# A change to a kernel

A Trainium2 kernel in raw Bass. Each change is traced through the code before it is run; then its result is given, and at the end why.

## The inputs

The reference program's inputs, by name, type and shape:

~~~text
x: float32 [64, 128, 256]
ctx_512: float32 [64, 128, 128]
fside_BxSxS_0: float32 [64, 128, 128]
L0_xattn_a_ln1_g: float32 [256]
L0_xattn_a_ln1_b: float32 [256]
L0_xattn_a_ln2_g: float32 [128]
L0_xattn_a_ln2_b: float32 [128]
L0_xattn_a_Wq: float32 [256, 256]
L0_xattn_a_bq: float32 [256]
L0_xattn_a_Wk: float32 [128, 256]
L0_xattn_a_bk: float32 [256]
L0_xattn_a_Wv: float32 [128, 256]
L0_xattn_a_bv: float32 [256]
L0_xattn_a_Wo: float32 [256, 256]
L0_xattn_a_bo: float32 [256]
L0_xattn_v_ln1_g: float32 [256]
L0_xattn_v_ln1_b: float32 [256]
L0_xattn_v_ln2_g: float32 [128]
L0_xattn_v_ln2_b: float32 [128]
L0_xattn_v_Wq: float32 [256, 256]
L0_xattn_v_bq: float32 [256]
L0_xattn_v_Wk: float32 [128, 256]
L0_xattn_v_bk: float32 [256]
L0_xattn_v_Wv: float32 [128, 256]
L0_xattn_v_bv: float32 [256]
L0_xattn_v_Wo: float32 [256, 256]
L0_xattn_v_bo: float32 [256]
L0_xattn_ln_g: float32 [256]
L0_xattn_ln_b: float32 [256]
L0_xattn_fc_W: float32 [256, 256]
L0_xattn_fc_b: float32 [256]
~~~

## The kernel

This version passes the check below. Parts that the changes do not touch are left out, as marked.

~~~python
import concourse.bass as bass
from concourse import mybir
from contextlib import ExitStack
FP32 = mybir.dt.float32
F32R = mybir.dt.float32r
ALU = mybir.AluOpType
ACT = mybir.ActivationFunctionType
AX = mybir.AxisListType
EPS = 1e-5
P = 128
WARM_UP = 16
RING = 4
def xattn_kernel(nc, x, ctx_in, fside, w_q, w_kv, w_o, fc_w, vector_cols, bias_rows, out):
    B, S, DT = x.shape
    E = w_q.shape[2]
    KT = DT // P
    KE = E // P
    PAIRS = B // 2
    SCALE = float(E) ** -0.5
    NORMS, BIASES = 8, 12
    LN1, LN2, LNF = (0, 3), (2, 5), 6
    BO, BFC = (0, 1), 2
# ... lines 23 to 27 left out
    with es:
        def sb(name, shape, dt=FP32):
            return es.enter_context(nc.sbuf_tensor(name, shape, dt))
        def pb(name):
            return es.enter_context(nc.psum_tensor(name, [P, 512], FP32))
        def sem(name):
            return es.enter_context(nc.semaphore(name))
        ident = sb("ident", [P, P])
        mean_dt = sb("mean_dt", [P, P])
# ... lines 37 to 51 left out
        first_exp = sb("first_exp", [P, 1])
# ... lines 53 to 63 left out
        f_hi = sb("f_hi", [P, KT, DT], F32R)
        f_lo = sb("f_lo", [P, KT, DT], F32R)
        x_all = sb("x_all", [P, PAIRS, 2, DT])
# ... lines 67 to 72 left out
        in_rstd = sb("in_rstd", [P, 2, 6])
        in_mean_rstd = sb("in_mean_rstd", [P, 2, 6])
        in_offset = sb("in_offset", [P, 2, 6])
        y_bn = sb("y_bn", [P, 2, 2, 6])
        y_mv = sb("y_mv", [P, 2, 2, 2])
        y_var_eps = sb("y_var_eps", [P, 2, 2])
        y_rstd = sb("y_rstd", [P, 2, 2])
        y_mean_rstd = sb("y_mean_rstd", [P, 2, 2])
        y_offset = sb("y_offset", [P, 2, 2])
        xn = sb("xn", [P, 2, 2, DT])
        xT_hi = [sb(f"xT_hi{s}", [P, KT, 2 * P], F32R) for s in range(2)]
        xT_lo = [sb(f"xT_lo{s}", [P, KT, 2 * P], F32R) for s in range(2)]
        cT = sb("cT", [P, 2, 2, 2, P])
        uT = sb("uT", [P, 2, 2, 2, P])
# ... lines 87 to 91 left out
        attnT = sb("attnT", [P, 2, 4, P])
        acT_hi = [sb(f"acT_hi{s}", [P, 4, P], F32R) for s in range(2)]
        acT_lo = [sb(f"acT_lo{s}", [P, 4, P], F32R) for s in range(2)]
        yn = sb("yn", [P, 2, 2, DT])
        yT_hi = [sb(f"yT_hi{s}", [P, KT, 2, P], F32R) for s in range(2)]
        yT_lo = [sb(f"yT_lo{s}", [P, KT, 2, P], F32R) for s in range(2)]
        result = sb("result", [P, 2, 2, DT])
        bank_xT, bank_cT, bank_s, bank_pT = pb("bank_xT"), pb("bank_cT"), pb("bank_s"), pb("bank_pT")
        bank_ac, bank_u, bank_y, bank_f = pb("bank_ac"), pb("bank_u"), pb("bank_y"), pb("bank_f")
        ident_made, consts_made, half_made = sem("ident_made"), sem("consts_made"), sem("half_made")
        cols_in, rows_in = sem("cols_in"), sem("rows_in")
        wq_in, wkv_in, wo_in, wf_in = sem("wq_in"), sem("wkv_in"), sem("wo_in"), sem("wf_in")
        diff_made, share_made = sem("diff_made"), sem("share_made")
        turn_q_made, turn_kv_made, added_q_made = sem("turn_q_made"), sem("turn_kv_made"), sem("added_q_made")
        q_turned, k_turned, v_turned = sem("q_turned"), sem("k_turned"), sem("v_turned")
        q2T_made, k2T_made, v2T_made = sem("q2T_made"), sem("k2T_made"), sem("v2T_made")
        f_scaled, f_means_made, f_folded = sem("f_scaled"), sem("f_means_made"), sem("f_folded")
        m_made, o_made = sem("m_made"), sem("o_made")
        hi_made, lo_made = sem("hi_made"), sem("lo_made")
        loaded = [sem(f"loaded{s}") for s in range(RING)]
        stored = [sem(f"stored{s}") for s in range(2)]
        in_bn_done, in_mv_done = sem("in_bn_done"), sem("in_mv_done")
        in_var_done, in_rstd_done = sem("in_var_done"), sem("in_rstd_done")
        in_prod_done, in_norm_ready = sem("in_prod_done"), sem("in_norm_ready")
        y_bn_done, y_mv_done = sem("y_bn_done"), sem("y_mv_done")
        y_var_done, y_rstd_done = sem("y_var_done"), sem("y_rstd_done")
        y_prod_done, y_norm_ready = sem("y_prod_done"), sem("y_norm_ready")
        xn_ready, cn_ready, yn_ready = sem("xn_ready"), sem("cn_ready"), sem("yn_ready")
        xT_done, cT_done, s_done, pT_done = sem("xT_done"), sem("cT_done"), sem("s_done"), sem("pT_done")
        ac_done, u_done, y_done, yT_done, f_done = (sem(n) for n in (
            "ac_done", "u_done", "y_done", "yT_done", "f_done"))
        xhi_ready, xlo_ready, cT_ready, uT_ready = (sem(n) for n in (
# ... lines 124 to 126 left out
        attnT_ready, achi_ready, aclo_ready = sem("attnT_ready"), sem("achi_ready"), sem("aclo_ready")
        y_ready, yhi_ready, ylo_ready, out_ready = (sem(n) for n in (
            "y_ready", "yhi_ready", "ylo_ready", "out_ready"))
        def is_pair(p):
            return not isinstance(p, int) or 0 <= p < PAIRS
        def wait_pairs(eng, semaphore, count):
            if not isinstance(count, int) or count > 0:
                eng.wait_ge(semaphore, count)
        def run_periods(eng, period, behind, ahead, skip=0, before={}):
            first = behind + skip
            rounds = (PAIRS - ahead - first) // RING
            after = first + rounds * RING
            for t in range(-ahead, first):
                before.get(t, lambda: None)()
                period(t, t)
            with eng.Fori(first, after - RING + 1, RING) as base:
                for j in range(RING):
                    period(base + j, first + j)
            for t in range(after, PAIRS + behind):
                period(t, t)
# ... lines 147 to 150 left out
        def bias_at(i, a, e):
            return (2 * i + a) * KE + e
        def yT_bank(p):
            if isinstance(p, int) and p >= PAIRS - 3:
                return (bank_xT, bank_cT, bank_xT)[p - (PAIRS - 3)]
            return bank_ac
        block = es.enter_context(nc.Block())
        @block.sync
        def _(sp):
            sp.dma_start(cols[:, :], vector_cols).then_inc(cols_in, 16)
            sp.dma_start(wq[:, :, :, :], w_q.rearrange("a (k p) e -> p a k e", p=P)).then_inc(wq_in, 16)
            def load(p, s):
                wait_pairs(sp, cn_ready, p - RING + 1)
                arrived = loaded[s % RING]
                sp.dma_start(x_all[:, bass.ds(p, 1), :, :], x_pairs[bass.ds(p, 1)].rearrange("p s b d -> s p b d")).then_inc(arrived, 16)
                sp.dma_start(raw[:, s % RING, 0, :, :], c_pairs[bass.ds(p, 1)].rearrange("p s b d -> s (p b) d")).then_inc(arrived, 16)
                sp.dma_start(raw[:, s % RING, 1, :, :], f_pairs[bass.ds(p, 1)].rearrange("p s b d -> s (p b) d")).then_inc(arrived, 16)
            def period(t, s):
                if is_pair(t - 4):
                    sp.wait_ge(out_ready, t - 4 + 1)
                    sp.dma_start(out_pairs[bass.ds(t - 4, 1)].rearrange("p s b d -> s (p b) d"),
                                 result[:, s % 2, :, :]).then_inc(stored[s % 2], 16)
                if is_pair(t + 5):
                    load(t + 5, s + 5)
            def load_wkv():
                sp.dma_start(wkv[:, :, :, :], w_kv.rearrange("a i p e -> p a i e")).then_inc(wkv_in, 16)
            def load_wo():
                sp.dma_start(rows[:, :, :], bias_rows).then_inc(rows_in, 16)
                sp.dma_start(wo[:, :, :, :], w_o.rearrange("a (k p) d -> p a k d", p=P)).then_inc(wo_in, 16)
            def load_wf():
                sp.dma_start(wf[:, :, :], fc_w.rearrange("(k p) d -> p k d", p=P)).then_inc(wf_in, 16)
            run_periods(sp, period, 4, 5, before={-4: load_wkv, -3: load_wo, -2: load_wf})
            for s in range(2):
                sp.wait_ge(stored[s], 16 * (PAIRS // 2))
        @block.gpsimd
        def _(pool):
            pool.memset(ident[:, :], 0.0).then_inc(ident_made, 1)
            pool.memset(eps[:, :], EPS)
            pool.memset(one[:, :], 1.0)
            pool.memset(minus_half[:, :], -0.5).then_inc(half_made, 1)
            pool.wait_ge(ident_made, 1)
            pool.affine_select(out=ident[:, :], in_=ident[:, :], compare_op=ALU.not_equal, fill=1.0,
                               base=0, pattern=[[-1, P]], channel_multiplier=1).then_inc(ident_made, 1)
            def norm_scalars(p, mv, mv_done, var_eps, var_done, rstd, rstd_done, prod, prod_done, offset, ready):
                pool.wait_ge(mv_done, p + 1)
                rows = var_eps.shape[1]
                pool.tensor_tensor(var_eps, mv[:, :, 1], eps[:, 0:rows], ALU.add).then_inc(var_done, 1)
                pool.wait_ge(var_done, p + 1)
                pool.tensor_tensor(rstd, var_eps, minus_half[:, 0:rows], ALU.pow).then_inc(rstd_done, 1)
                pool.wait_ge(rstd_done, p + 1)
                pool.tensor_tensor(prod, mv[:, :, 0], rstd, ALU.mult).then_inc(prod_done, 1)
                pool.wait_ge(prod_done, p + 1)
                pool.tensor_tensor(offset, one[:, 0:rows], prod, ALU.subtract).then_inc(ready, 1)
            pool.wait_ge(half_made, 1)
            def period(t, s):
                if is_pair(t + 2):
                    p, w = t + 2, s % 2
                    wait_pairs(pool, xn_ready, p - 1)
                    norm_scalars(p, in_mv[:, w], in_mv_done, in_var_eps[:, w], in_var_done, in_rstd[:, w],
                                 in_rstd_done, in_mean_rstd[:, w], in_prod_done, in_offset[:, w], in_norm_ready)
                    pool.wait_ge(in_norm_ready, p + 1)
                    wait_pairs(pool, ac_done, p - 3)
                if is_pair(t - 2):
                    w = s % 2
                    norm_scalars(t - 2, y_mv[:, w], y_mv_done, y_var_eps[:, w], y_var_done, y_rstd[:, w],
                                 y_rstd_done, y_mean_rstd[:, w], y_prod_done, y_offset[:, w], y_norm_ready)
                if is_pair(t + 2):
                    w, r = s % 2, (s + 2) % RING
                    for a in range(2):
                        for b in range(2):
                            i = 2 + 2 * a + b
                            last = pool.tensor_scalar(cn[:, r, a, b, :], raw[:, r, a, b, :], in_rstd[:, w, i:i + 1],
                                                      in_offset[:, w, i:i + 1], ALU.mult, ALU.add)
                    last.then_inc(cn_ready, 1)
                if is_pair(t):
                    w = s % 2
                    pool.wait_ge(inv_ready, t + 1)
                    wait_pairs(pool, pT_done, t - 1)
                    pool.tensor_tensor(attn[:, w], exps[:, w], inv_sum[:, w].unsqueeze(2).to_broadcast([P, 4, P]),
                                       ALU.mult).then_inc(attn_ready, 1)
            run_periods(pool, period, 2, 2)
        @block.scalar
        def _(act):
            def make_q2T():
                act.wait_ge(q_turned, 2)
                act.wait_ge(added_q_made, 1)
                for a in range(2):
                    for e in range(KE):
                        act.activation(q2T[:, a, e, :].rearrange("p (k n) -> p k n", k=KT), q_parts[a][e][:, :, 0:P],
                                       ACT.Identity, bias=added_q[:, a, e:e + 1]).then_inc(q2T_made, 1)
            def make_m_hi():
                act.wait_ge(m_made, 1)
                act.activation(flat(m_hi), bank_m[:, :], ACT.Copy, scale=SCALE).then_inc(hi_made, 1)
            def make_v2T():
                act.wait_ge(v_turned, 1)
                for a in range(2):
                    for e in range(KE):
                        at = (a * KE + e) * P
                        act.activation(v2T[:, a, e, :], bank_v[:, at:at + P], ACT.Identity,
                                       bias=bias_share[:, bias_at(2, a, e):bias_at(2, a, e) + 1]).then_inc(v2T_made, 1)
            def make_o_hi():
                act.wait_ge(o_made, 1)
                act.activation(flat(o_hi), bank_o[:, :], ACT.Copy).then_inc(hi_made, 1)
            def make_f_hi():
                act.wait_ge(f_folded, 1)
                act.activation(flat(f_hi), flat(f2), ACT.Copy).then_inc(hi_made, 1)
            def make_exps(t, w):
                act.wait_ge(max_ready, t + 1)
                wait_pairs(act, attn_ready, t - 1)
                for i in range(4):
                    last = act.activation(exps[:, w, i, :], bank_s[:, i * P:(i + 1) * P], ACT.Exp,
                                          bias=neg_max[:, w, i:i + 1], accum_out=exp_sum[:, w, i:i + 1])
                last.then_inc(exp_ready, 1)
            act.wait_ge(consts_made, 1)
            act.activation(first_exp[:, :], mean_dt[:, 0:1], ACT.Exp)
            def period(t, s):
                w, v = s % 2, (s + 1) % 2
                ramp = isinstance(t, int) and t < 3
                if is_pair(t - 3):
                    act.wait_ge(yT_done, t - 3 + 1)
                    act.activation(flat(yT_hi[v]), yT_bank(t - 3)[:, :], ACT.Copy).then_inc(yhi_ready, 1)
                if is_pair(t + 1):
                    act.wait_ge(xT_done, t + 1 + 1)
                    wait_pairs(act, u_done, t + 1 - 1)
                    act.activation(flat(xT_hi[v]), bank_xT[:, :], ACT.Copy).then_inc(xhi_ready, 1)
                if isinstance(t, int) and t == -1:
                    make_m_hi()
                if isinstance(t, int) and t == 1:
                    make_f_hi()
                if is_pair(t - 1):
                    act.wait_ge(pT_done, t - 1 + 1)
                    wait_pairs(act, ac_done, t - 1 - 1)
                    act.activation(flat(attnT[:, v]), bank_pT[:, :], ACT.Copy).then_inc(attnT_ready, 1)
                if is_pair(t + 1):
                    act.wait_ge(cT_done, t + 1 + 1)
                    wait_pairs(act, s_done, t + 1 - 1)
                    act.activation(flat(cT[:, v]), bank_cT[:, :], ACT.Copy).then_inc(cT_ready, 1)
                if is_pair(t) and ramp:
                    make_exps(t, w)
                if is_pair(t + 2):
                    act.wait_ge(in_norm_ready, t + 2 + 1)
                    wait_pairs(act, xT_done, t + 2 - 1)
                    for b in range(2):
                        last = act.activation(xn[:, w, b, :], x_all[:, bass.ds(t + 2, 1), b, :], ACT.Identity,
                                              bias=in_offset[:, w, b:b + 1], scale=in_rstd[:, w, b:b + 1])
                    last.then_inc(xn_ready, 1)
                if isinstance(t, int) and t == -1:
                    make_o_hi()
                if is_pair(t - 1):
                    act.wait_ge(ac_done, t - 1 + 1)
                    wait_pairs(act, y_done, t - 1 - 1)
                    act.activation(flat(acT_hi[v]), bank_ac[:, :], ACT.Copy).then_inc(achi_ready, 1)
                if is_pair(t) and not ramp:
                    make_exps(t, w)
                if is_pair(t + 1):
                    act.wait_ge(u_done, t + 1 + 1)
                    wait_pairs(act, s_done, t + 1 - 1)
                    act.activation(flat(uT[:, v]), bank_u[:, :], ACT.Copy).then_inc(uT_ready, 1)
                if is_pair(t - 2):
                    act.wait_ge(y_norm_ready, t - 2 + 1)
                    for b in range(2):
                        last = act.activation(yn[:, w, b, :], y[:, (s - 2) % RING, b, :], ACT.Identity,
                                              bias=y_offset[:, w, b:b + 1], scale=y_rstd[:, w, b:b + 1])
                    last.then_inc(yn_ready, 1)
            run_periods(act, period, 3, 2, before={-2: make_q2T, -1: make_v2T})
        @block.vector
        def _(dve):
            dve.memset(mean_dt[:, :], 1.0 / DT)
            dve.memset(mean_dc[:, :], 1.0 / P).then_inc(consts_made, 1)
            dve.wait_ge(cols_in, 16)
            dve.tensor_tensor(shift_less_gain[:, :], cols[:, NORMS:2 * NORMS], cols[:, 0:NORMS],
# ... lines 322 to 332 left out
            dve.tensor_scalar(bias_share[:, 0:2 * KE], bias_cols[:, 0:2 * KE], 1.0 / DT, None, ALU.mult)
            dve.tensor_scalar(bias_share[:, 2 * KE:], bias_cols[:, 2 * KE:], 1.0 / P, None, ALU.mult).then_inc(share_made, 1)
            dve.wait_ge(share_made, 1)
            for a in range(2):
# ... lines 337 to 355 left out
            def make_m_lo():
                dve.wait_ge(hi_made, 1)
                dve.scalar_tensor_tensor(flat(m_lo), bank_m[:, :], SCALE, flat(m_hi).bitcast(FP32),
                                         ALU.mult, ALU.subtract).then_inc(lo_made, 1)
            def scale_f():
                dve.wait_ge(wf_in, 16)
                for k in range(KT):
                    last = dve.tensor_scalar(scaled_f[:, k, :], wf[:, k, :],
                                             shift_less_gain[:, LNF + k:LNF + k + 1], None, ALU.mult)
                last.then_inc(f_scaled, 1)
            def fold_f():
                dve.wait_ge(f_means_made, 1)
                for k in range(KT):
                    last = dve.scalar_tensor_tensor(f2[:, k, :], wf[:, k, :], cols[:, LNF + k:LNF + k + 1],
                                                    bank_fm[:, 0:DT], ALU.mult, ALU.add)
                last.then_inc(f_folded, 1)
            def make_o_lo():
                dve.wait_ge(hi_made, 2)
                dve.tensor_tensor(flat(o_lo), bank_o[:, :], flat(o_hi).bitcast(FP32), ALU.subtract).then_inc(lo_made, 1)
            def make_f_lo():
                dve.wait_ge(hi_made, 3)
                dve.tensor_tensor(flat(f_lo), flat(f2), flat(f_hi).bitcast(FP32), ALU.subtract).then_inc(lo_made, 1)
            def aggregate_y(w):
                for b in range(2):
                    last = dve.bn_aggr(y_mv[:, w, b, :], y_bn[:, w, b, :])
                last.then_inc(y_mv_done, 1)
            def period(t, s):
                w, v, r = s % 2, (s + 1) % 2, s % RING
                last_y = isinstance(t, int) and t - 2 == PAIRS - 1
                if is_pair(t - 2):
                    dve.wait_ge(y_bn_done, t - 2 + 1)
                    wait_pairs(dve, y_norm_ready, t - 2 - 1)
                if last_y:
                    aggregate_y(w)
                if is_pair(t - 4):
                    p = t - 4
                    dve.wait_ge(f_done, p + 1)
                    wait_pairs(dve, stored[w], 8 * (p - w))
                    dve.tensor_tensor(flat(result[:, w]), bank_f[:, :], flat(y[:, r]), ALU.add).then_inc(out_ready, 1)
                if is_pair(t - 2) and not last_y:
                    aggregate_y(w)
                if is_pair(t - 3):
                    dve.wait_ge(yhi_ready, t - 3 + 1)
                    dve.tensor_tensor(flat(yT_lo[v]), yT_bank(t - 3)[:, :], flat(yT_hi[v]).bitcast(FP32),
                                      ALU.subtract).then_inc(ylo_ready, 1)
                if is_pair(t + 1):
                    dve.wait_ge(xhi_ready, t + 1 + 1)
                    dve.tensor_tensor(flat(xT_lo[v]), bank_xT[:, :], flat(xT_hi[v]).bitcast(FP32),
                                      ALU.subtract).then_inc(xlo_ready, 1)
                if isinstance(t, int) and t == -1:
                    make_m_lo()
# ... lines 407 to 410 left out
                if is_pair(t):
                    dve.wait_ge(s_done, t + 1)
                    wait_pairs(dve, exp_ready, t - 1)
                    dve.tensor_reduce(neg_max[:, w], bank_s[:, :].rearrange("p (i k) -> p i k", i=4), AX.X, ALU.max,
                                      negate=True).then_inc(max_ready, 1)
                if is_pair(t + 3):
                    dve.wait_ge(loaded[(s + 3) % RING], 12 * (t + 3 - (s + 3) % RING) + 48)
                    for b in range(2):
                        dve.bn_stats(in_bn[:, v, b, :], x_all[:, bass.ds(t + 3, 1), b, :])
                if is_pair(t - 1):
                    dve.wait_ge(achi_ready, t - 1 + 1)
                    dve.tensor_tensor(flat(acT_lo[v]), bank_ac[:, :], flat(acT_hi[v]).bitcast(FP32),
                                      ALU.subtract).then_inc(aclo_ready, 1)
                if is_pair(t + 3):
                    for i in range(4):
                        last = dve.bn_stats(in_bn[:, v, 2 + i, :], raw[:, (s + 3) % RING, i // 2, i % 2, :])
                    last.then_inc(in_bn_done, 1)
                    wait_pairs(dve, in_norm_ready, t + 3 - 1)
                    dve.wait_ge(in_bn_done, t + 3 + 1)
                if is_pair(t):
# ... lines 431 to 433 left out
                if is_pair(t + 3):
                    for i in range(6):
                        last = dve.bn_aggr(in_mv[:, v, i, :], in_bn[:, v, i, :])
                    last.then_inc(in_mv_done, 1)
                if is_pair(t - 1):
                    p = t - 1
                    dve.wait_ge(y_done, p + 1)
                    dve.tensor_tensor(y[:, (s - 1) % RING], bank_y[:, :].rearrange("p (b d) -> p b d", b=2),
                                      x_all[:, bass.ds(p, 1), :, :].rearrange("p o b d -> p (o b) d"),
                                      ALU.add).then_inc(y_ready, 1)
                    dve.wait_ge(y_ready, p + 1)
                    for b in range(2):
                        last = dve.bn_stats(y_bn[:, v, b, :], y[:, (s - 1) % RING, b, :])
                    last.then_inc(y_bn_done, 1)
            run_periods(dve, period, 4, 3, skip=2, before={-2: make_added_q_k2T, 0: scale_f, 1: fold_f})
        @block.tensor
        def _(pe):
            pe.wait_ge(ident_made, 2)
            for _ in range(WARM_UP):
                pe.transpose(bank_f[:, 0:P], ident[:, :], ident[:, :])
            pe.wait_ge(turn_q_made, 1)
            pe.wait_ge(wq_in, 16)
            for a in range(2):
# ... lines 457 to 460 left out
                last.then_inc(q_turned, 1)
            def turn(i, bank, done):
                for a in range(2):
                    for e in range(KE):
                        at = (a * KE + e) * P
                        last = pe.matmul(bank[:, at:at + P], wkv[:, a, i, e * P:(e + 1) * P], turn_kv[:, a, :],
                                         start=True, stop=True)
                last.then_inc(done, 1)
            pe.wait_ge(turn_kv_made, 1)
            pe.wait_ge(wkv_in, 16)
# ... lines 471 to 481 left out
            def make_f_means():
                pe.wait_ge(consts_made, 1)
                pe.wait_ge(f_scaled, 1)
                for k in range(KT):
                    pe.matmul(bank_fm[:, 0:DT], mean_dt[:, :], scaled_f[:, k, :], start=(k == 0), stop=False)
                pe.matmul(bank_fm[:, 0:DT], mean_dt[0:1, :], rows[0:1, BFC, :], start=False,
                          stop=True).then_inc(f_means_made, 1)
            def make_o():
                pe.wait_ge(rows_in, 16)
                pe.wait_ge(wo_in, 16)
                pe.wait_ge(v2T_made, 2 * KE)
                for a in range(2):
                    o = bank_o[:, a * DT:(a + 1) * DT]
                    for e in range(KE):
                        pe.matmul(o, v2T[:, a, e, :], wo[:, a, e, :], start=(e == 0), stop=False)
                    last = pe.matmul(o, mean_dc[0:1, :], rows[0:1, BO[a], :], start=False, stop=True)
                last.then_inc(o_made, 1)
            def period(t, s):
                w, v = s % 2, (s + 1) % 2
                if is_pair(t + 1):
                    p = t + 1
                    pe.wait_ge(xn_ready, p + 1)
                    wait_pairs(pe, xlo_ready, p)
                    for k in range(KT):
                        for b in range(2):
                            at = (2 * k + b) * P
                            last = pe.transpose(bank_xT[:, at:at + P], xn[:, v, b, k * P:(k + 1) * P], ident[:, :])
                    last.then_inc(xT_done, 1)
                if is_pair(t - 1):
                    pe.wait_ge(attn_ready, t - 1 + 1)
                    wait_pairs(pe, attnT_ready, t - 1)
                    for i in range(4):
                        last = pe.transpose(bank_pT[:, i * P:(i + 1) * P], attn[:, v, i, :], ident[:, :])
                    last.then_inc(pT_done, 1)
                if is_pair(t + 1):
                    p, r = t + 1, (s + 1) % RING
                    pe.wait_ge(cn_ready, p + 1)
                    wait_pairs(pe, cT_ready, p)
                    for a in range(2):
                        for b in range(2):
                            at = (2 * a + b) * P
                            last = pe.transpose(bank_cT[:, at:at + P], cn[:, r, a, b, :], ident[:, :])
                    last.then_inc(cT_done, 1)
                if isinstance(t, int) and t == -1:
                    make_o()
                if is_pair(t):
                    pe.wait_ge(cT_ready, t + 1)
                    pe.wait_ge(uT_ready, t + 1)
                    wait_pairs(pe, exp_ready, t)
                    for a in range(2):
                        for b in range(2):
                            at = (2 * a + b) * P
                            last = pe.matmul(bank_s[:, at:at + P], uT[:, w, a, b, :], cT[:, w, a, b, :],
                                             start=True, stop=True)
                    last.then_inc(s_done, 1)
                if is_pair(t - 1):
                    pe.wait_ge(attnT_ready, t - 1 + 1)
                    if isinstance(t, int) and t == PAIRS:
                        pe.wait_ge(aclo_ready, t - 1)
                    else:
                        wait_pairs(pe, ylo_ready, t - 2)
                    for i in range(4):
                        last = pe.matmul(bank_ac[:, i * P:(i + 1) * P], cn[:, (s - 1) % RING, i // 2, i % 2, :],
                                         attnT[:, v, i, :], start=True, stop=True)
                    last.then_inc(ac_done, 1)
                if isinstance(t, int) and t == -1:
                    pe.wait_ge(lo_made, 1)
                if is_pair(t + 1):
                    pe.wait_ge(xhi_ready, t + 1 + 1)
                    wait_pairs(pe, uT_ready, t + 1)
                    for a in range(2):
                        u = bank_u[:, a * 2 * P:(a + 1) * 2 * P]
# ... lines 554 to 556 left out
                        if a == 0:
                            pe.wait_ge(xlo_ready, t + 1 + 1)
                        for k in range(KT):
                            last = pe.matmul(u, m_hi[:, a, k, :], xT_lo[v][:, k, :], start=False, stop=(k == KT - 1))
                    last.then_inc(u_done, 1)
                if isinstance(t, int) and t == 1:
                    pe.wait_ge(lo_made, 2)
                if is_pair(t - 1):
                    pe.wait_ge(achi_ready, t - 1 + 1)
                    wait_pairs(pe, y_ready, t - 1)
                    for b in range(2):
                        o = bank_y[:, b * DT:(b + 1) * DT]
                        for a in range(2):
                            pe.matmul(o, acT_hi[v][:, 2 * a + b, :], o_hi[:, a, :], start=(a == 0), stop=False)
                            pe.matmul(o, acT_hi[v][:, 2 * a + b, :], o_lo[:, a, :], start=False, stop=False)
                        if b == 0:
                            pe.wait_ge(aclo_ready, t - 1 + 1)
                        for a in range(2):
                            last = pe.matmul(o, acT_lo[v][:, 2 * a + b, :], o_hi[:, a, :], start=False, stop=(a == 1))
                    last.then_inc(y_done, 1)
                if isinstance(t, int) and t == 3:
                    pe.wait_ge(lo_made, 3)
                if is_pair(t - 3):
                    pe.wait_ge(ylo_ready, t - 3 + 1)
                    wait_pairs(pe, out_ready, t - 3)
                    for b in range(2):
                        o = bank_f[:, b * DT:(b + 1) * DT]
                        for k in range(KT):
                            pe.matmul(o, yT_hi[v][:, k, b, :], f_hi[:, k, :], start=(k == 0), stop=False)
                            pe.matmul(o, yT_hi[v][:, k, b, :], f_lo[:, k, :], start=False, stop=False)
                            last = pe.matmul(o, yT_lo[v][:, k, b, :], f_hi[:, k, :], start=False, stop=(k == KT - 1))
                    last.then_inc(f_done, 1)
                if is_pair(t - 2):
                    pe.wait_ge(yn_ready, t - 2 + 1)
                    if yT_bank(t - 2) is bank_ac:
                        wait_pairs(pe, aclo_ready, t)
                    elif t - 2 == PAIRS - 3:
                        pe.wait_ge(xlo_ready, PAIRS)
                    elif t - 2 == PAIRS - 2:
                        pe.wait_ge(cT_ready, PAIRS)
                    else:
                        pe.wait_ge(ylo_ready, PAIRS - 2)
                    for k in range(KT):
                        for b in range(2):
                            at = (2 * k + b) * P
                            last = pe.transpose(yT_bank(t - 2)[:, at:at + P], yn[:, w, b, k * P:(k + 1) * P], ident[:, :])
                    last.then_inc(yT_done, 1)
            run_periods(pe, period, 3, 1, skip=1, before={1: make_f_means})
def flat(ap):
    ap = ap[:]
    names = " ".join("abcdef"[:len(ap.shape) - 1])
    return ap.rearrange(f"p {names} -> p ({names})") if len(ap.shape) > 2 else ap
def kernel(**inputs):
    import numpy as _np
# ... lines 611 to 628 left out
    for name, a in laid.items():
        a = _np.ascontiguousarray(a)
        arrays[f"in_{name}"] = a
        args.append(nc.dram_tensor(f"in_{name}", a.shape, _mybir.dt.from_np(a.dtype), kind="ExternalInput").ap())
    shape = laid["x"].shape
    args.append(nc.dram_tensor("out_0", shape, _mybir.dt.from_np(laid["x"].dtype), kind="ExternalOutput").ap())
# ... lines 635 to 638 left out
~~~

## The check

Each version is built for the chip and then run in the instruction-level simulator with its race detector on. The run must end, and the outputs must be finite and agree with the reference within bounds. A version can fail by a data race, a semaphore race, a deadlock, NaN or inf, wrong values, a read of memory that it has not written, or a refusal by the build. The simulator fills memory that was never written with NaN and refuses most reads of bytes that still belong to an earlier tile.

## Change 1, to the kernel above

~~~diff
--- before.py
+++ after.py
@@ -9,6 +9,7 @@
 EPS = 1e-5
 P = 128
 WARM_UP = 16
+EARLY = 1
 RING = 4
 def xattn_kernel(nc, x, ctx_in, fside, w_q, w_kv, w_o, fc_w, vector_cols, bias_rows, out):
     B, S, DT = x.shape
@@ -110,6 +111,8 @@
         hi_made, lo_made = sem("hi_made"), sem("lo_made")
         loaded = [sem(f"loaded{s}") for s in range(RING)]
         stored = [sem(f"stored{s}") for s in range(2)]
+        y_first_done, yn_second_ready = sem("y_first_done"), sem("yn_second_ready")
+        f_first_done, out_first_ready = sem("f_first_done"), sem("out_first_ready")
         in_bn_done, in_mv_done = sem("in_bn_done"), sem("in_mv_done")
         in_var_done, in_rstd_done = sem("in_var_done"), sem("in_rstd_done")
         in_prod_done, in_norm_ready = sem("in_prod_done"), sem("in_norm_ready")
@@ -154,6 +157,12 @@
             if isinstance(p, int) and p >= PAIRS - 3:
                 return (bank_xT, bank_cT, bank_xT)[p - (PAIRS - 3)]
             return bank_ac
+        def is_last(p):
+            return isinstance(p, int) and p == PAIRS - 1
+        def y_bank(p, b):
+            return (bank_y, bank_s)[b] if is_last(p) else bank_y
+        def f_bank(p, b):
+            return (bank_f, bank_pT)[b] if is_last(p) else bank_f
         block = es.enter_context(nc.Block())
         @block.sync
         def _(sp):
@@ -166,7 +175,11 @@
                 sp.dma_start(raw[:, s % RING, 0, :, :], c_pairs[bass.ds(p, 1)].rearrange("p s b d -> s (p b) d")).then_inc(arrived, 16)
                 sp.dma_start(raw[:, s % RING, 1, :, :], f_pairs[bass.ds(p, 1)].rearrange("p s b d -> s (p b) d")).then_inc(arrived, 16)
             def period(t, s):
-                if is_pair(t - 4):
+                if is_last(t - 4):
+                    for b, ready in enumerate((out_first_ready, out_ready)):
+                        sp.wait_ge(ready, 1 if b == 0 else PAIRS)
+                        sp.dma_start(out[2 * PAIRS - 2 + b], result[:, s % 2, b, :]).then_inc(stored[s % 2], 16)
+                elif is_pair(t - 4):
                     sp.wait_ge(out_ready, t - 4 + 1)
                     sp.dma_start(out_pairs[bass.ds(t - 4, 1)].rearrange("p s b d -> s (p b) d"),
                                  result[:, s % 2, :, :]).then_inc(stored[s % 2], 16)
@@ -181,7 +194,7 @@
                 sp.dma_start(wf[:, :, :], fc_w.rearrange("(k p) d -> p k d", p=P)).then_inc(wf_in, 16)
             run_periods(sp, period, 4, 5, before={-4: load_wkv, -3: load_wo, -2: load_wf})
             for s in range(2):
-                sp.wait_ge(stored[s], 16 * (PAIRS // 2))
+                sp.wait_ge(stored[s], 16 * (PAIRS // 2 + s))
         @block.gpsimd
         def _(pool):
             pool.memset(ident[:, :], 0.0).then_inc(ident_made, 1)
@@ -254,64 +267,87 @@
             def make_f_hi():
                 act.wait_ge(f_folded, 1)
                 act.activation(flat(f_hi), flat(f2), ACT.Copy).then_inc(hi_made, 1)
-            def make_exps(t, w):
+            act.wait_ge(consts_made, 1)
+            act.activation(first_exp[:, :], mean_dt[:, 0:1], ACT.Exp)
+            def yn_high(t, v):
+                act.wait_ge(yT_done, t - 3 + 1)
+                act.activation(flat(yT_hi[v]), yT_bank(t - 3)[:, :], ACT.Copy).then_inc(yhi_ready, 1)
+            def xn_high(t, v):
+                act.wait_ge(xT_done, t + 1 + 1)
+                wait_pairs(act, u_done, t + 1 - 1)
+                act.activation(flat(xT_hi[v]), bank_xT[:, :], ACT.Copy).then_inc(xhi_ready, 1)
+            def take_attnT(t, v):
+                act.wait_ge(pT_done, t - 1 + 1)
+                wait_pairs(act, ac_done, t - 1 - 1)
+                act.activation(flat(attnT[:, v]), bank_pT[:, :], ACT.Copy).then_inc(attnT_ready, 1)
+            def take_cT(t, v):
+                act.wait_ge(cT_done, t + 1 + 1)
+                wait_pairs(act, s_done, t + 1 - 1)
+                act.activation(flat(cT[:, v]), bank_cT[:, :], ACT.Copy).then_inc(cT_ready, 1)
+            def normalise_x(t, w):
+                act.wait_ge(in_norm_ready, t + 2 + 1)
+                wait_pairs(act, xT_done, t + 2 - 1)
+                for b in range(2):
+                    last = act.activation(xn[:, w, b, :], x_all[:, bass.ds(t + 2, 1), b, :], ACT.Identity,
+                                          bias=in_offset[:, w, b:b + 1], scale=in_rstd[:, w, b:b + 1])
+                last.then_inc(xn_ready, 1)
+            def ac_high(t, v):
+                act.wait_ge(ac_done, t - 1 + 1)
+                wait_pairs(act, y_done, t - 1 - 1)
+                act.activation(flat(acT_hi[v]), bank_ac[:, :], ACT.Copy).then_inc(achi_ready, 1)
+            def exponentials(t, w):
                 act.wait_ge(max_ready, t + 1)
                 wait_pairs(act, attn_ready, t - 1)
                 for i in range(4):
                     last = act.activation(exps[:, w, i, :], bank_s[:, i * P:(i + 1) * P], ACT.Exp,
                                           bias=neg_max[:, w, i:i + 1], accum_out=exp_sum[:, w, i:i + 1])
                 last.then_inc(exp_ready, 1)
-            act.wait_ge(consts_made, 1)
-            act.activation(first_exp[:, :], mean_dt[:, 0:1], ACT.Exp)
+            def take_uT(t, v):
+                act.wait_ge(u_done, t + 1 + 1)
+                wait_pairs(act, s_done, t + 1 - 1)
+                act.activation(flat(uT[:, v]), bank_u[:, :], ACT.Copy).then_inc(uT_ready, 1)
+            def normalise_y(t, s):
+                w = s % 2
+                act.wait_ge(y_norm_ready, t - 2 + 1)
+                for b in range(1 if is_last(t - 2) else 2):
+                    last = act.activation(yn[:, w, b, :], y[:, (s - 2) % RING, b, :], ACT.Identity,
+                                          bias=y_offset[:, w, b:b + 1], scale=y_rstd[:, w, b:b + 1])
+                last.then_inc(yn_ready, 1)
             def period(t, s):
                 w, v = s % 2, (s + 1) % 2
-                ramp = isinstance(t, int) and t < 3
-                if is_pair(t - 3):
-                    act.wait_ge(yT_done, t - 3 + 1)
-                    act.activation(flat(yT_hi[v]), yT_bank(t - 3)[:, :], ACT.Copy).then_inc(yhi_ready, 1)
+                first, last = isinstance(t, int) and t <= EARLY, isinstance(t, int) and t >= PAIRS - 1
+                if is_pair(t - 3) and not last:
+                    yn_high(t, v)
                 if is_pair(t + 1):
-                    act.wait_ge(xT_done, t + 1 + 1)
-                    wait_pairs(act, u_done, t + 1 - 1)
-                    act.activation(flat(xT_hi[v]), bank_xT[:, :], ACT.Copy).then_inc(xhi_ready, 1)
+                    xn_high(t, v)
                 if isinstance(t, int) and t == -1:
                     make_m_hi()
                 if isinstance(t, int) and t == 1:
                     make_f_hi()
                 if is_pair(t - 1):
-                    act.wait_ge(pT_done, t - 1 + 1)
-                    wait_pairs(act, ac_done, t - 1 - 1)
-                    act.activation(flat(attnT[:, v]), bank_pT[:, :], ACT.Copy).then_inc(attnT_ready, 1)
+                    take_attnT(t, v)
+                if is_pair(t - 3) and last:
+                    yn_high(t, v)
                 if is_pair(t + 1):
-                    act.wait_ge(cT_done, t + 1 + 1)
-                    wait_pairs(act, s_done, t + 1 - 1)
-                    act.activation(flat(cT[:, v]), bank_cT[:, :], ACT.Copy).then_inc(cT_ready, 1)
-                if is_pair(t) and ramp:
-                    make_exps(t, w)
-                if is_pair(t + 2):
-                    act.wait_ge(in_norm_ready, t + 2 + 1)
-                    wait_pairs(act, xT_done, t + 2 - 1)
-                    for b in range(2):
-                        last = act.activation(xn[:, w, b, :], x_all[:, bass.ds(t + 2, 1), b, :], ACT.Identity,
-                                              bias=in_offset[:, w, b:b + 1], scale=in_rstd[:, w, b:b + 1])
-                    last.then_inc(xn_ready, 1)
+                    take_cT(t, v)
+                if is_pair(t) and (first or last):
+                    exponentials(t, w)
+                if is_pair(t + 2) and not first:
+                    normalise_x(t, w)
                 if isinstance(t, int) and t == -1:
                     make_o_hi()
                 if is_pair(t - 1):
-                    act.wait_ge(ac_done, t - 1 + 1)
-                    wait_pairs(act, y_done, t - 1 - 1)
-                    act.activation(flat(acT_hi[v]), bank_ac[:, :], ACT.Copy).then_inc(achi_ready, 1)
-                if is_pair(t) and not ramp:
-                    make_exps(t, w)
+                    ac_high(t, v)
+                if is_pair(t + 2) and first:
+                    normalise_x(t, w)
+                if is_pair(t) and not (first or last):
+                    exponentials(t, w)
+                if is_pair(t - 2) and isinstance(t, int) and t == 2:
+                    normalise_y(t, s)
                 if is_pair(t + 1):
-                    act.wait_ge(u_done, t + 1 + 1)
-                    wait_pairs(act, s_done, t + 1 - 1)
-                    act.activation(flat(uT[:, v]), bank_u[:, :], ACT.Copy).then_inc(uT_ready, 1)
-                if is_pair(t - 2):
-                    act.wait_ge(y_norm_ready, t - 2 + 1)
-                    for b in range(2):
-                        last = act.activation(yn[:, w, b, :], y[:, (s - 2) % RING, b, :], ACT.Identity,
-                                              bias=y_offset[:, w, b:b + 1], scale=y_rstd[:, w, b:b + 1])
-                    last.then_inc(yn_ready, 1)
+                    take_uT(t, v)
+                if is_pair(t - 2) and not (isinstance(t, int) and t == 2):
+                    normalise_y(t, s)
             run_periods(act, period, 3, 2, before={-2: make_q2T, -1: make_v2T})
         @block.vector
         def _(dve):
@@ -381,17 +417,30 @@
                 last.then_inc(y_mv_done, 1)
             def period(t, s):
                 w, v, r = s % 2, (s + 1) % 2, s % RING
-                last_y = isinstance(t, int) and t - 2 == PAIRS - 1
+                last_y = is_last(t - 2)
                 if is_pair(t - 2):
                     dve.wait_ge(y_bn_done, t - 2 + 1)
                     wait_pairs(dve, y_norm_ready, t - 2 - 1)
                 if last_y:
                     aggregate_y(w)
+                    dve.wait_ge(y_norm_ready, PAIRS)
+                    dve.tensor_scalar(yn[:, w, 1, :], y[:, (s - 2) % RING, 1, :], y_rstd[:, w, 1:2], y_offset[:, w, 1:2],
+                                      ALU.mult, ALU.add).then_inc(yn_second_ready, 1)
                 if is_pair(t - 4):
                     p = t - 4
-                    dve.wait_ge(f_done, p + 1)
+                    if is_last(p):
+                        dve.wait_ge(f_first_done, 1)
+                    else:
+                        dve.wait_ge(f_done, p + 1)
                     wait_pairs(dve, stored[w], 8 * (p - w))
-                    dve.tensor_tensor(flat(result[:, w]), bank_f[:, :], flat(y[:, r]), ALU.add).then_inc(out_ready, 1)
+                    if is_last(p):
+                        for b, ready in enumerate((out_first_ready, out_ready)):
+                            if b == 1:
+                                dve.wait_ge(f_done, PAIRS)
+                            dve.tensor_tensor(result[:, w, b, :], f_bank(p, b)[:, b * DT:(b + 1) * DT], y[:, r, b, :],
+                                              ALU.add).then_inc(ready, 1)
+                    else:
+                        dve.tensor_tensor(flat(result[:, w]), bank_f[:, :], flat(y[:, r]), ALU.add).then_inc(out_ready, 1)
                 if is_pair(t - 2) and not last_y:
                     aggregate_y(w)
                 if is_pair(t - 3):
@@ -437,13 +486,21 @@
                     last.then_inc(in_mv_done, 1)
                 if is_pair(t - 1):
                     p = t - 1
-                    dve.wait_ge(y_done, p + 1)
-                    dve.tensor_tensor(y[:, (s - 1) % RING], bank_y[:, :].rearrange("p (b d) -> p b d", b=2),
-                                      x_all[:, bass.ds(p, 1), :, :].rearrange("p o b d -> p (o b) d"),
-                                      ALU.add).then_inc(y_ready, 1)
-                    dve.wait_ge(y_ready, p + 1)
-                    for b in range(2):
-                        last = dve.bn_stats(y_bn[:, v, b, :], y[:, (s - 1) % RING, b, :])
+                    if is_last(p):
+                        for b, done in enumerate((y_first_done, y_done)):
+                            dve.wait_ge(done, 1 if b == 0 else PAIRS)
+                            dve.tensor_tensor(y[:, p % RING, b, :], y_bank(p, b)[:, b * DT:(b + 1) * DT], x_all[:, p, b, :],
+                                              ALU.add).then_inc(y_ready, 1)
+                            dve.wait_ge(y_ready, p + 1 + b)
+                            last = dve.bn_stats(y_bn[:, v, b, :], y[:, p % RING, b, :])
+                    else:
+                        dve.wait_ge(y_done, p + 1)
+                        dve.tensor_tensor(y[:, (s - 1) % RING], bank_y[:, :].rearrange("p (b d) -> p b d", b=2),
+                                          x_all[:, bass.ds(p, 1), :, :].rearrange("p o b d -> p (o b) d"),
+                                          ALU.add).then_inc(y_ready, 1)
+                        dve.wait_ge(y_ready, p + 1)
+                        for b in range(2):
+                            last = dve.bn_stats(y_bn[:, v, b, :], y[:, (s - 1) % RING, b, :])
                     last.then_inc(y_bn_done, 1)
             run_periods(dve, period, 4, 3, skip=2, before={-2: make_added_q_k2T, 0: scale_f, 1: fold_f})
         @block.tensor
@@ -496,8 +553,40 @@
                         pe.matmul(o, v2T[:, a, e, :], wo[:, a, e, :], start=(e == 0), stop=False)
                     last = pe.matmul(o, mean_dc[0:1, :], rows[0:1, BO[a], :], start=False, stop=True)
                 last.then_inc(o_made, 1)
+            def dense(p, slot):
+                if isinstance(p, int) and p == 0:
+                    pe.wait_ge(lo_made, 3)
+                pe.wait_ge(ylo_ready, p + 1)
+                wait_pairs(pe, out_ready, p)
+                for b in range(2):
+                    o = f_bank(p, b)[:, b * DT:(b + 1) * DT]
+                    for k in range(KT):
+                        pe.matmul(o, yT_hi[slot][:, k, b, :], f_hi[:, k, :], start=(k == 0), stop=False)
+                        pe.matmul(o, yT_hi[slot][:, k, b, :], f_lo[:, k, :], start=False, stop=False)
+                        last = pe.matmul(o, yT_lo[slot][:, k, b, :], f_hi[:, k, :], start=False, stop=(k == KT - 1))
+                    if b == 0 and is_last(p):
+                        last.then_inc(f_first_done, 1)
+                last.then_inc(f_done, 1)
+            def turn_yn(p, slot):
+                pe.wait_ge(yn_ready, p + 1)
+                if is_last(p):
+                    pe.wait_ge(yn_second_ready, 1)
+                if yT_bank(p) is bank_ac:
+                    wait_pairs(pe, aclo_ready, p + 2)
+                elif p == PAIRS - 3:
+                    pe.wait_ge(xlo_ready, PAIRS)
+                elif p == PAIRS - 2:
+                    pe.wait_ge(cT_ready, PAIRS)
+                else:
+                    pe.wait_ge(ylo_ready, PAIRS - 2)
+                for k in range(KT):
+                    for b in range(2):
+                        at = (2 * k + b) * P
+                        last = pe.transpose(yT_bank(p)[:, at:at + P], yn[:, slot, b, k * P:(k + 1) * P], ident[:, :])
+                last.then_inc(yT_done, 1)
             def period(t, s):
                 w, v = s % 2, (s + 1) % 2
+                delayed = isinstance(t, int) and t == PAIRS - 1
                 if is_pair(t + 1):
                     p = t + 1
                     pe.wait_ge(xn_ready, p + 1)
@@ -513,6 +602,9 @@
                     for i in range(4):
                         last = pe.transpose(bank_pT[:, i * P:(i + 1) * P], attn[:, v, i, :], ident[:, :])
                     last.then_inc(pT_done, 1)
+                if isinstance(t, int) and t == PAIRS:
+                    dense(t - 4, w)
+                    turn_yn(t - 3, v)
                 if is_pair(t + 1):
                     p, r = t + 1, (s + 1) % RING
                     pe.wait_ge(cn_ready, p + 1)
@@ -565,7 +657,7 @@
                     pe.wait_ge(achi_ready, t - 1 + 1)
                     wait_pairs(pe, y_ready, t - 1)
                     for b in range(2):
-                        o = bank_y[:, b * DT:(b + 1) * DT]
+                        o = y_bank(t - 1, b)[:, b * DT:(b + 1) * DT]
                         for a in range(2):
                             pe.matmul(o, acT_hi[v][:, 2 * a + b, :], o_hi[:, a, :], start=(a == 0), stop=False)
                             pe.matmul(o, acT_hi[v][:, 2 * a + b, :], o_lo[:, a, :], start=False, stop=False)
@@ -573,34 +665,13 @@
                             pe.wait_ge(aclo_ready, t - 1 + 1)
                         for a in range(2):
                             last = pe.matmul(o, acT_lo[v][:, 2 * a + b, :], o_hi[:, a, :], start=False, stop=(a == 1))
+                        if b == 0 and isinstance(t, int) and t == PAIRS:
+                            last.then_inc(y_first_done, 1)
                     last.then_inc(y_done, 1)
-                if isinstance(t, int) and t == 3:
-                    pe.wait_ge(lo_made, 3)
-                if is_pair(t - 3):
-                    pe.wait_ge(ylo_ready, t - 3 + 1)
-                    wait_pairs(pe, out_ready, t - 3)
-                    for b in range(2):
-                        o = bank_f[:, b * DT:(b + 1) * DT]
-                        for k in range(KT):
-                            pe.matmul(o, yT_hi[v][:, k, b, :], f_hi[:, k, :], start=(k == 0), stop=False)
-                            pe.matmul(o, yT_hi[v][:, k, b, :], f_lo[:, k, :], start=False, stop=False)
-                            last = pe.matmul(o, yT_lo[v][:, k, b, :], f_hi[:, k, :], start=False, stop=(k == KT - 1))
-                    last.then_inc(f_done, 1)
-                if is_pair(t - 2):
-                    pe.wait_ge(yn_ready, t - 2 + 1)
-                    if yT_bank(t - 2) is bank_ac:
-                        wait_pairs(pe, aclo_ready, t)
-                    elif t - 2 == PAIRS - 3:
-                        pe.wait_ge(xlo_ready, PAIRS)
-                    elif t - 2 == PAIRS - 2:
-                        pe.wait_ge(cT_ready, PAIRS)
-                    else:
-                        pe.wait_ge(ylo_ready, PAIRS - 2)
-                    for k in range(KT):
-                        for b in range(2):
-                            at = (2 * k + b) * P
-                            last = pe.transpose(yT_bank(t - 2)[:, at:at + P], yn[:, w, b, k * P:(k + 1) * P], ident[:, :])
-                    last.then_inc(yT_done, 1)
+                if is_pair(t - 3) and not delayed:
+                    dense(t - 3, v)
+                if is_pair(t - 2) and not delayed:
+                    turn_yn(t - 2, w)
             run_periods(pe, period, 3, 1, skip=1, before={1: make_f_means})
 def flat(ap):
     ap = ap[:]
~~~

### Trace

1. The diff, hunk by hunk.
   - `EARLY = 1` is a new constant.
   - Four semaphores are added: `y_first_done`, `yn_second_ready`, `f_first_done`, `out_first_ready`.
   - `is_last`, `y_bank` and `f_bank` send half b=1 of the last pair to `bank_s` and `bank_pT`.
   - SP stores the last pair in two DMAs on `stored[s % 2]`, and the final wait becomes `16 * (PAIRS // 2 + s)`.
   - ACT steps become functions and are reordered by `first` and `last`. `normalise_y` does only b=0 for the last pair.
   - DVE normalises b=1 of the last `yn`, splits the last `result`, and splits the last `y`, which increments `y_ready` twice.
   - PE moves the tail into `dense` and `turn_yn`. At t = PAIRS-1 both are skipped, and at t = PAIRS they run early, followed by that period's own.

2. Is `is_last` ever wrongly false in a loop? It needs an int. For DVE, first = 6, rounds = (PAIRS-3-6)//4, after = 6+4*rounds ≤ PAIRS-3. The loop's highest t is at most PAIRS-4, so t-1 never reaches PAIRS-1. For PE, first = 4 and after ≤ PAIRS-1, so t = PAIRS-1 and PAIRS are unrolled. For ACT, first = 3 and after ≤ PAIRS-2, so t = PAIRS-1 is unrolled. For SP, first = 4 and after ≤ PAIRS-5. All special periods have integer t. In unrolled periods s = t, while in loops s = first+j, congruent mod 4 to t. Good.

3. Store count. The passing code waits 16*(PAIRS//2) per slot, so PAIRS is even. The last pair p = PAIRS-1 is odd, and `stored[s % 2]` at t = PAIRS+3 is slot 1. Slot 1 gets PAIRS/2-1 single stores plus two: 16*(PAIRS/2+1), matching `PAIRS // 2 + s`. The DVE wait for result slot 1 at p = PAIRS-1 is `8 * (p - w)` = 8*(PAIRS-2) = 16*(PAIRS/2-1): all earlier slot-1 stores, and none of the two new ones is issued yet. Slot parity holds: w = (PAIRS+3)%2 = 1. The target `out[2 * PAIRS - 2 + b]` is [S, DT] against `result[:, 1, b, :]` [P, DT], the batches of the last pair if `out_pairs` groups consecutive batches; its definition is left out, but x_pairs' use as "p s b d" from B=2*PAIRS fits.

4. Is `stored[1]` met by different increments ambiguously? The two last DMAs share it with only the final wait at the full total, so no intermediate value is tested. Before that, the second-to-last slot-1 store and the first half-store: the DVE wait at 16*(PAIRS/2-1) precedes the DVE add that raises `out_first_ready`, on which the half-store waits. Ordered.

5. ACT reorder, early end: `first` is t ≤ 1, where the older `ramp` was t < 3. In t = -2: is_pair(0) gives `normalise_x`. At t = -1: xn_high(0), m_hi, take_cT(0), o_hi, then normalise_x for pair 1, then take_uT(0). `normalise_x` at -1 waits `in_norm_ready` 2 and `xT_done` 1 (t+1=1). At t = -1 o_hi now goes before normalise_x. Does o_hi need anything normalise_x gives? `o_made` comes from make_o on PE at t=-1 after transposes of pair 0 (`xn_ready` 1, `cn_ready` 1). No need of `xn_ready` 2. Fine.
   t=0: xn_high(1), take_cT(1), exponentials(0), normalise_x(2), take_uT(1). take_cT(1) waits `s_done` ≥ 1: PE at t=0 transposes xn 1, cn 1, matmul s(0) after cT_ready 1 and uT_ready 1. Good. Exponentials(0) need max(0), after s(0). Fine.
   t=1: xn_high(2), make_f_hi, take_attnT(0), take_cT(2), exponentials(1), ac_high(0), normalise_x(3), take_uT(2). ac_high(0) waits `ac_done` 1: PE t=1 after s(1), which waits `exp_ready` 1, `uT_ready` 2. Fine. The DVE acT_lo follows achi_ready. Pool in_norm(3) needs DVE t=0 mv and `xn_ready` 2 (ACT t=-1), and `ac_done, p-3`=0. No cycle.

6. t=2: `first` false, so normalise_x(4), ac_high(1), exponentials(2), normalise_y(0), take_uT(3). The move of exponentials(2) after ac_high(1) matches the steady order. Now normalise_y(0) precedes take_uT(3). It needs `y_norm_ready` 1: Pool period t=2, after norm_scalars(4) whose in_mv(4) is DVE t=1, and `ac_done, p - 3` = 1. y_mv(0) is DVE t=2 aggregate_y, placed at its start, needing y_bn_done 1 from DVE t=1, needing y_done 1 from PE t=1. PE t=1's y(0) waits `uT_ready` no more than 2 for u(2); fine. PE at t=2 u(3) needs `uT_ready` 3 from ACT t=1. Nothing needed by y_norm(0) depends on uT(3). Closed.

7. Steady exponentials follow ac_high(t-1): ac(t-1) on PE comes after s(t), fine as before. The late end: t = PAIRS-1 places exponentials before ac_high; s(PAIRS-1) is already made, the max is on DVE before acT_lo. Also yn_high moves after take_attnT for t ≥ PAIRS-1.

8. Does yn_high at t = PAIRS-1 match PE? Let N = PAIRS. ACT at N-1: attnT(N-2), yn_high(N-4), exps(N-1), ac_high(N-2). PE at N-1: pT(N-2), s(N-1), then ac(N-2), which waits `ylo_ready, t - 2` = N-3, thus ylo(N-4), so the bank is read out. yn(N-4) was transposed at PE t=N-2 (`turn_yn(t-2)`). DVE at N-1: result(N-5), aggregate_y(N-3), ylo(N-4), max(N-1). result(N-5) waits `f_done` N-4: dense(N-5) at PE t=N-2. All before. Exps waits max(N-1), after ylo(N-4), after yhi(N-4), earlier on ACT. Closed.

9. PE t = N-1 skips dense(N-4) and turn_yn(N-3). At t = N, order: pT(N-1), dense(N-4), turn_yn(N-3), ac(N-1), y(N-1), dense(N-3), turn_yn(N-2). Slots: dense(t-4, w): the pair N-4 slot in yT was v at t=N-1, i.e. N%2 = w at N. Right. turn_yn(t-3, v): yn for N-3 was w at N-1 = (N-1)%2 = v at N. Right.

10. Waits of that. `attn_ready` N for pT(N-1): Pool t=N-1, after norm_scalars(N-3), independent of the delayed pieces. dense(N-4) waits ylo N-3, out_ready N-4 (result(N-5), DVE t=N-1). turn_yn(N-3) uses bank_xT, waits yn_ready N-2 (ACT t=N-1, y_norm(N-3)) and `xlo_ready, PAIRS`. Fine. ACT t=N: attnT(N-1), yn_high(N-3), ac_high(N-1), normalise_y(N-2). DVE t=N: result(N-4) on f_done N-3, aggregate_y(N-2), ylo(N-3), aclo(N-1), then y(N-1). For bank_ac, ac(N-1) waits `aclo_ready` N-1: bank_ac's last reader was aclo(N-2). ylo(N-4) came earlier on DVE. Good.

11. yT slot overwrite: yn_high(N-3) into slot v(N)=(N+1)%2 overwrites yT of N-5, whose dense was at t=N-2; yhi is gated by yT_done(N-3), later on PE. yn_high(N-2) at t=N+1 waits yT_done N-1, after dense(N-4). Good. yn slot: normalise_y(N-2) at ACT t=N writes slot N%2, last read by turn_yn(N-4) at PE N-2. normalise_y(N-1) writes slot (N-1)%2, read by turn_yn(N-3): ACT's yn_high(N-3) waited its yT_done. The new DVE write of yn b=1 at DVE t=N+1: DVE waited yhi(N-3) at t=N, which followed yT_done N-2. Ordered transitively.

12. bank_s at y(N-1), b=1. Last bank_s readers: max(N-1) and exps(N-1). PE's pT(N-1) waited `attn_ready` N, whose Pool producer waited `inv_ready` N, after exps. Ordered. bank_pT for dense(N-1): reader attnT(N-1) by ACT; ac(N-1) waited attnT_ready N. Ordered. Start flags: half b=1 in bank_s alone, `start=(a == 0)`; only one group in that bank. Reads use the same b*DT columns.

13. y(N-1): `y_first_done` incremented after b=0's last matmul; DVE reads bank_y while PE writes bank_s: different banks. But with b=1, does PE re-touch bank_y? No further y. `wait_pairs(pe, y_ready, t - 1)` = N-1, before the extra increments. DVE's `y_ready` waits are N then N+1; increments N and N+1 come from DVE in order, each waited. `x_all[:, p, b, :]` with int p: shape [P, DT]; y[:, p % 4, b]; s-1=p. Fine. The waits for y(N-1): `aclo_ready` N inside b=0, given by DVE before y. Good. `y_bn_done` follows the second bn_stats; both writers on one in-order queue, as with the older pair of bn_stats.

14. DVE t=N+1: aggregate_y(N-1) first, then waits y_norm_ready N: Pool t=N+1 produces it from y_mv_done N. Before this Pool needs nothing of DVE t=N+1. Then DVE writes yn b=1: operands y_rstd `[:, w, 1:2]`, fp32, legal two pointer scalars of one dtype, mult by rstd, add offset. w=(N+1)%2 as ACT's. offset = one - mean*rstd as in ACT, same formula. No wait on ACT's engine; y slot (s-2)%4=(N-1)%4. Then result(N-3): f_done N-2 from PE t=N. Then ylo(N-2) after yhi(N-2). No cycle: PE t=N+1 does dense(N-2), waiting ylo N-1, then turn_yn(N-1).

15. turn_yn(N-1) waits yn_ready N, yn_second_ready, `ylo_ready` N-2 for bank_xT. The else branch covers p=N-1; the passing bank was the same: last reader of bank_xT is ylo(N-3), count N-2. Good. dense(N-2) at t=N+1 has `out_ready` N-2 = result(N-3). Good. yT_bank(N-2) is bank_cT with `cT_ready` N.

16. PE t=N+2: dense(N-1): `out_ready` N-1 = result(N-2), DVE t=N+2. DVE t=N+2: result(N-2), then ylo(N-1). Good. b=0 gives f_first_done, b=1 into bank_pT gives f_done N. DVE t=N+3 reads bank_f on f_first_done, bank_pT on f_done. `out_first_ready` 1, `out_ready` N. SP's two waits match. When b=0, last.then_inc adds one increment to that instruction only; `last` in b=1 is another. Good.

17. Can a loop `dense` compare fail? `p == PAIRS - 3` in `turn_yn` is reached only when yT_bank is not bank_ac, so p is int. `wait_pairs(pe, aclo_ready, p + 2)` equals the older t. For p=0, int t=2: aclo 2, as before. `lo_made` 3 at p=0 is t=3, same place. At p symbolic `pe.wait_ge(ylo_ready, p + 1)` fine.

18. The removed ramp at t=2 and `last` shadowing: in ACT `period`, `last` is a bool local; nested functions have their own. Names `take_*` are defined before `run_periods`. attnT(N-1)'s order at t=N: take_attnT before yn_high; PE turn_yn(N-3) precedes ac(N-1), neither waits in reverse. xn: normalise_x before ac_high or after is gated by xT_done either way.

19. Slot reuse of exps and acT is unchanged in waits. acT_hi(N-1) is gated by y_done N-1. ACT's normalise_y of b=0 with y half from DVE is gated through y_norm_ready. In N-1's PE order, the transposes' shift leaves bank_f: dense(N-3) at t=N waits out_ready N-3 = result(N-4), DVE t=N, before y(N-1) there. Good; DVE result(N-4) needs dense(N-4), earlier at PE t=N. No cycle.

20. Weighing. No fault was found. The riskiest new access is y(N-1)'s write into bank_s against ACT's exps, closed by `pe.wait_ge(attn_ready, t - 1 + 1)` through Pool's `inv_ready` wait; the printed text omits the instruction raising `inv_ready`, so that link rests on its name and on attn needing the exponential sums. A residual risk lies in same-queue tail orderings. The forecast is that the version passes.

Verdict before the run: it passes the check (chance of passing: 83 in 100).

### Result

The version passed the check.

## Why change 1 passed

A near version failed with a data race:

~~~text
PsumBankConflict: PSUM bank conflict (core 0): DVE READ(bank_y) and the earlier PE WRITE(bank_y) both use PSUM bank 6, partitions 0-31, and nothing orders them: the earlier instruction is PE instruction #1925 and engine DVE is only synchronized with PE instructions through #1919.
Prior Instruction I-2696 :  PE Matmult out=[dt.float32@bank_y_set+256:[[512, 128], [1, 256]]] in=[dt.float32r@o_hi_set+256:[[512, 128], [1, 256]], dt.float32r@acT_lo1_set+384:[[512, 128], [1, 128]]] start_tensor_calc=False stop_tensor_calc=True tile_size=(128, 128) tile_position=(0, 0)  update:S[y_done]++1
[cut]
~~~

From that version to this one (the hunks that bear on the fault; 7 others are left out):

~~~diff
--- before.py
+++ after.py
@@ -157,4 +158,10 @@
                 return (bank_xT, bank_cT, bank_xT)[p - (PAIRS - 3)]
             return bank_ac
+        def is_last(p):
+            return isinstance(p, int) and p == PAIRS - 1
+        def y_bank(p, b):
+            return (bank_y, bank_s)[b] if is_last(p) else bank_y
+        def f_bank(p, b):
+            return (bank_f, bank_pT)[b] if is_last(p) else bank_f
         block = es.enter_context(nc.Block())
         @block.sync
@@ -466,8 +487,8 @@
                 if is_pair(t - 1):
                     p = t - 1
-                    if isinstance(p, int) and p == PAIRS - 1:
+                    if is_last(p):
                         for b, done in enumerate((y_first_done, y_done)):
                             dve.wait_ge(done, 1 if b == 0 else PAIRS)
-                            dve.tensor_tensor(y[:, p % RING, b, :], bank_y[:, b * DT:(b + 1) * DT], x_all[:, p, b, :],
+                            dve.tensor_tensor(y[:, p % RING, b, :], y_bank(p, b)[:, b * DT:(b + 1) * DT], x_all[:, p, b, :],
                                               ALU.add).then_inc(y_ready, 1)
                             dve.wait_ge(y_ready, p + 1 + b)
@@ -635,5 +658,5 @@
                     wait_pairs(pe, y_ready, t - 1)
                     for b in range(2):
-                        o = bank_y[:, b * DT:(b + 1) * DT]
+                        o = y_bank(t - 1, b)[:, b * DT:(b + 1) * DT]
                         for a in range(2):
                             pe.matmul(o, acT_hi[v][:, 2 * a + b, :], o_hi[:, a, :], start=(a == 0), stop=False)
~~~

The place that could most easily break is the last pair's `y`, now read in halves. DVE is released for half b=0 by `dve.wait_ge(done, 1 if b == 0 else PAIRS)` on `y_first_done`, while PE is still issuing the matmuls of half b=1.

In the near version both halves sat in `bank_y`: PE wrote `o = bank_y[:, b * DT:(b + 1) * DT]`. The message names exactly that: a DVE read of `bank_y` against PE's write at `bank_y_set+256`, the instruction that raises `y_done`, with DVE synchronized only through PE #1919. Disjoint columns do not help: the rule, in the message and in the Trainium skill's PSUM page, goes by bank and partition quadrant.

Here `return (bank_y, bank_s)[b] if is_last(p) else bank_y` gives half b=1 its own bank, used by both PE and DVE. `bank_s` is free by then: `pe.wait_ge(attn_ready, t - 1 + 1)` comes earlier on PE, and Pool's `attn` follows the last exponentials through `inv_ready`, whose producer is left out.

The same split for the dense output uses `bank_pT`, whose last reader raises `attnT_ready`, awaited before `ac(N-1)`.

On a chip. No chip run of this version is shown, and a pass in the simulator leaves that open.

The trace in hindsight. Steps 12 and 13 decided it: separate banks, with DVE reading `bank_y` "while PE writes bank_s". The pass settles the `inv_ready` link that steps 12 and 20 left on an unprinted line, as far as the simulator's race detector goes.

Step 2's loop bounds recount correctly. Step 14's "result(N-3): f_done N-2 from PE t=N" recounts correctly. Step 3 rested on `out_pairs`, left out. Step 5 is false in two waits: at t = -1 `normalise_x` asks `xT_done` for t+2-1 = 0, not 1, and at t = 0 `take_cT` asks `s_done` for t+1-1 = 0, not 1, and `wait_pairs` waits for nothing at a count of 0. Step 19 is false in "gated by y_done N-1": at t = N `ac_high` waits `y_done` for t-1-1 = N-2, raised by y(N-3), the pair that last used that slot. Neither slip touches the verdict.

To carry over. When a consumer is released after the first half of a PSUM result while TensorE still writes the second, check that the halves lie in different banks or partition quadrants and that the borrowed bank's last readers are awaited first.
